# Prologue rework: new order of the VectorE work for the first batches, and filler matmuls that keep TensorE's clock up until the main loop is under way

A Trainium2 kernel in raw Bass, reviewed for correctness before it was run.

## The reference

~~~python
import numpy as np
import jax
import jax.numpy as jnp
def _softmax(x, axis=-1):
    return jax.nn.softmax(x, axis=axis)
def _gelu(x):
    return jax.nn.gelu(x, approximate=True)
def _silu(x):
    return jax.nn.silu(x)
def _sigmoid(x):
    return jax.nn.sigmoid(x)
def _layernorm(x, axis=-1, eps=1e-05):
    m = jnp.mean(x, axis=axis, keepdims=True)
    v = jnp.var(x, axis=axis, keepdims=True)
    return (x - m) / jnp.sqrt(v + eps)
def _scatter_add(tgt, idx, src, axis=0):
    return tgt.at[idx].add(src)
def _segment_sum(src, seg, n):
    return jax.ops.segment_sum(src, seg, n)
kernel_name = 'mk_seq_preln_d2_jaxref_r8_5a2305'
def setup_inputs(seed: int=0):
    np.random.seed(seed)
    _w = jnp.asarray
    def _L0_attn_setup():
        import jax, jax.numpy as jnp
        import numpy as np
        NUM_HEADS = 16
        LAMBDA = 0.1
        HADAMARD_SCALE = 0.05
        ROPE_BASE = 10000.0
        def _rope(t):
            hd = t.shape[-1]
            S = t.shape[2]
            half = hd // 2
            inv_freq = 1.0 / ROPE_BASE ** (jnp.arange(half, dtype=jnp.float32) / half)
            ang = jnp.arange(S, dtype=jnp.float32)[:, None] * inv_freq[None, :]
            cos = jnp.cos(ang).astype(t.dtype)
            sin = jnp.sin(ang).astype(t.dtype)
            t1, t2 = (t[..., :half], t[..., half:])
            return jnp.concatenate([t1 * cos - t2 * sin, t2 * cos + t1 * sin], axis=-1)
        def _rotate_half(t):
            half = t.shape[-1] // 2
            return jnp.concatenate([-t[..., half:], t[..., :half]], axis=-1)
        key = jax.random.key(seed)
        ks = jax.random.split(key, 6)
        B, S, D = (2, 256, 128)
        scale = 1.0 / np.sqrt(D).astype(np.float32)
        x = jax.random.normal(ks[0], (B, S, D), jnp.float32)
        Wq = jax.random.normal(ks[1], (D, D), jnp.float32) * scale
        Wk = jax.random.normal(ks[2], (D, D), jnp.float32) * scale
        Wv = jax.random.normal(ks[3], (D, D), jnp.float32) * scale
        Wo = jax.random.normal(ks[4], (D, D), jnp.float32) * scale
        gate_w = jax.random.normal(ks[5], (D // NUM_HEADS,), jnp.float32) * 0.01
        return {'x': x, 'Wq': Wq, 'Wk': Wk, 'Wv': Wv, 'Wo': Wo, 'gate_w': gate_w}
    _L0_attn_in = _L0_attn_setup()
    def _L0_ffn_setup():
        import jax, jax.numpy as jnp
        import numpy as np
        HIDDEN = 128
        INTER = 512
        key = jax.random.key(seed)
        k1, k2, k3, k4, k5 = jax.random.split(key, 5)
        hidden_states = jax.random.normal(k1, (4, 256, HIDDEN), dtype=jnp.float32)
        W1 = jax.random.normal(k2, (HIDDEN, INTER), dtype=jnp.float32) * (1.0 / np.sqrt(HIDDEN))
        b1 = jax.random.normal(k3, (INTER,), dtype=jnp.float32) * 0.02
        W2 = jax.random.normal(k4, (INTER, HIDDEN), dtype=jnp.float32) * (1.0 / np.sqrt(INTER))
        b2 = jax.random.normal(k5, (HIDDEN,), dtype=jnp.float32) * 0.02
        return {'hidden_states': hidden_states, 'W1': W1, 'b1': b1, 'W2': W2, 'b2': b2}
    _L0_ffn_in = _L0_ffn_setup()
    def _L1_attn_setup():
        import jax, jax.numpy as jnp
        import numpy as np
        import math
        H = 16
        EPS = 1e-05
        key = jax.random.key(seed)
        ks = jax.random.split(key, 4)
        B, T, D = (2, 256, 128)
        s = 1.0 / math.sqrt(D)
        return {'x': jax.random.normal(ks[0], (B, T, D), dtype=jnp.float32), 'ln_g': jnp.ones((D,), jnp.float32), 'ln_b': jnp.zeros((D,), jnp.float32), 'Wq': jax.random.normal(ks[1], (D, D), jnp.float32) * s, 'bq': jnp.zeros((D,), jnp.float32), 'Wk': jax.random.normal(ks[2], (D, D), jnp.float32) * s, 'bk': jnp.zeros((D,), jnp.float32), 'Wv': jax.random.normal(ks[3], (D, D), jnp.float32) * s, 'bv': jnp.zeros((D,), jnp.float32)}
    _L1_attn_in = _L1_attn_setup()
    def _L1_ffn_setup():
        import jax, jax.numpy as jnp
        import numpy as np
        DIM = 128
        HIDDEN = 384
        SCALE = 1.0 / 127.0
        def _dequant(w_int, dtype):
            return w_int.astype(dtype) * jnp.asarray(SCALE, dtype)
        key = jax.random.key(seed)
        k_x, k_g, k_u, k_d = jax.random.split(key, 4)
        x = jax.random.normal(k_x, (4, 256, DIM), dtype=jnp.float32)
        w_gate = jax.random.randint(k_g, (HIDDEN, DIM), -127, 128, dtype=jnp.int32)
        w_up = jax.random.randint(k_u, (HIDDEN, DIM), -127, 128, dtype=jnp.int32)
        w_down = jax.random.randint(k_d, (DIM, HIDDEN), -127, 128, dtype=jnp.int32)
        return {'x': x, 'w_gate': w_gate, 'w_up': w_up, 'w_down': w_down}
    _L1_ffn_in = _L1_ffn_setup()
    _d = {'L0_attn_x': _L0_attn_in['x'], 'L0_attn_Wq': _L0_attn_in['Wq'], 'L0_attn_Wk': _L0_attn_in['Wk'], 'L0_attn_Wv': _L0_attn_in['Wv'], 'L0_attn_Wo': _L0_attn_in['Wo'], 'L0_attn_gate_w': _L0_attn_in['gate_w'], 'L0_ffn_W1': _L0_ffn_in['W1'], 'L0_ffn_b1': _L0_ffn_in['b1'], 'L0_ffn_W2': _L0_ffn_in['W2'], 'L0_ffn_b2': _L0_ffn_in['b2'], 'L1_attn_ln_g': _L1_attn_in['ln_g'], 'L1_attn_ln_b': _L1_attn_in['ln_b'], 'L1_attn_Wq': _L1_attn_in['Wq'], 'L1_attn_bq': _L1_attn_in['bq'], 'L1_attn_Wk': _L1_attn_in['Wk'], 'L1_attn_bk': _L1_attn_in['bk'], 'L1_attn_Wv': _L1_attn_in['Wv'], 'L1_attn_bv': _L1_attn_in['bv'], 'L1_ffn_w_gate': _L1_ffn_in['w_gate'], 'L1_ffn_w_up': _L1_ffn_in['w_up'], 'L1_ffn_w_down': _L1_ffn_in['w_down']}
    _x0 = _d['L0_attn_x']
    _d['L0_attn_x'] = jax.random.normal(jax.random.fold_in(jax.random.key(seed), 1), (8, 256, 128), dtype=_x0.dtype)
    del _x0
    return _d
def reference(L0_attn_x, L0_attn_Wq, L0_attn_Wk, L0_attn_Wv, L0_attn_Wo, L0_attn_gate_w, L0_ffn_W1, L0_ffn_b1, L0_ffn_W2, L0_ffn_b2, L1_attn_ln_g, L1_attn_ln_b, L1_attn_Wq, L1_attn_bq, L1_attn_Wk, L1_attn_bk, L1_attn_Wv, L1_attn_bv, L1_ffn_w_gate, L1_ffn_w_up, L1_ffn_w_down):
    def _L0_attn_ref(x, Wq, Wk, Wv, Wo, gate_w):
        import jax, jax.numpy as jnp
        import numpy as np
        NUM_HEADS = 16
        LAMBDA = 0.1
        HADAMARD_SCALE = 0.05
        ROPE_BASE = 10000.0
        def _rope(t):
            hd = t.shape[-1]
            S = t.shape[2]
            half = hd // 2
            inv_freq = 1.0 / ROPE_BASE ** (jnp.arange(half, dtype=jnp.float32) / half)
            ang = jnp.arange(S, dtype=jnp.float32)[:, None] * inv_freq[None, :]
            cos = jnp.cos(ang).astype(t.dtype)
            sin = jnp.sin(ang).astype(t.dtype)
            t1, t2 = (t[..., :half], t[..., half:])
            return jnp.concatenate([t1 * cos - t2 * sin, t2 * cos + t1 * sin], axis=-1)
        def _rotate_half(t):
            half = t.shape[-1] // 2
            return jnp.concatenate([-t[..., half:], t[..., :half]], axis=-1)
        B, S, D = x.shape
        H = NUM_HEADS
        hd = D // H
        def heads(W):
            return (x @ W.T).reshape(B, S, H, hd).transpose(0, 2, 1, 3)
        Q = _rope(heads(Wq))
        K = _rope(heads(Wk))
        V = heads(Wv)
        causal = jnp.tril(jnp.ones((S, S), dtype=bool))
        inv_sqrt_d = 1.0 / jnp.sqrt(jnp.asarray(hd, x.dtype))
        def attend(q, k):
            s = (jnp.einsum('bhsd,bhtd->bhst', q, k) + LAMBDA * jnp.einsum('bhsd,bhtd->bhst', q * q, k * k)) * inv_sqrt_d
            s = jnp.where(causal, s, jnp.asarray(-1000000000.0, s.dtype))
            a = jax.nn.softmax(s, axis=-1)
            return jnp.einsum('bhst,bhtd->bhsd', a, V)
        out1 = attend(Q, K)
        out2 = attend(_rotate_half(Q), _rotate_half(K))
        out = 0.5 * (out1 + out2) + HADAMARD_SCALE * (out1 * out2) * gate_w
        out = out.transpose(0, 2, 1, 3).reshape(B, S, D)
        return out @ Wo.T
    def _L0_ffn_ref(hidden_states, W1, b1, W2, b2):
        import jax, jax.numpy as jnp
        import numpy as np
        HIDDEN = 128
        INTER = 512
        h = jax.nn.relu(jnp.einsum('bsh,hi->bsi', hidden_states, W1) + b1)
        return jnp.einsum('bsi,ih->bsh', h, W2) + b2
    def _L1_attn_ref(x, ln_g, ln_b, Wq, bq, Wk, bk, Wv, bv):
        import jax, jax.numpy as jnp
        import numpy as np
        import math
        H = 16
        EPS = 1e-05
        B, T, D = x.shape
        mu = jnp.mean(x, axis=-1, keepdims=True)
        var = jnp.mean(jnp.square(x - mu), axis=-1, keepdims=True)
        xn = (x - mu) * jax.lax.rsqrt(var + EPS) * ln_g + ln_b
        q = (xn @ Wq + bq).reshape(B, T, H, D // H)
        k = (xn @ Wk + bk).reshape(B, T, H, D // H)
        v = (xn @ Wv + bv).reshape(B, T, H, D // H)
        scale = 1.0 / math.sqrt(D // H)
        attn = jnp.einsum('bnhd,bmhd->bnmh', q, k) * scale
        w = jax.nn.softmax(attn, axis=2)
        y = jnp.einsum('bnmh,bmhd->bnhd', w, v).reshape(B, T, D)
        return y
    def _L1_ffn_ref(x, w_gate, w_up, w_down):
        import jax, jax.numpy as jnp
        import numpy as np
        DIM = 128
        HIDDEN = 384
        SCALE = 1.0 / 127.0
        def _dequant(w_int, dtype):
            return w_int.astype(dtype) * jnp.asarray(SCALE, dtype)
        wg = _dequant(w_gate, x.dtype)
        wu = _dequant(w_up, x.dtype)
        wd = _dequant(w_down, x.dtype)
        gate = jnp.einsum('bsd,hd->bsh', x, wg)
        up = jnp.einsum('bsd,hd->bsh', x, wu)
        h = jax.nn.silu(gate) * up
        return jnp.einsum('bsh,dh->bsd', h, wd)
    x = L0_attn_x
    x = x + _L0_attn_ref(_layernorm(x, axis=-1), L0_attn_Wq, L0_attn_Wk, L0_attn_Wv, L0_attn_Wo, L0_attn_gate_w)
    x = x + _L0_ffn_ref(_layernorm(x, axis=-1), L0_ffn_W1, L0_ffn_b1, L0_ffn_W2, L0_ffn_b2)
    x = x + _L1_attn_ref(_layernorm(x, axis=-1), L1_attn_ln_g, L1_attn_ln_b, L1_attn_Wq, L1_attn_bq, L1_attn_Wk, L1_attn_bk, L1_attn_Wv, L1_attn_bv)
    x = x + _L1_ffn_ref(_layernorm(x, axis=-1), L1_ffn_w_gate, L1_ffn_w_up, L1_ffn_w_down)
    return x
_drawn_inputs = setup_inputs
def setup_inputs(seed=0):
    import zlib
    import numpy as np
    out = dict(_drawn_inputs(seed))
    spreads = {'L1_attn_ln_g': (1.0, 0.2),
     'L1_attn_ln_b': (0.0, 0.1),
     'L1_attn_bq': (0.0, 0.56),
     'L1_attn_bk': (0.0, 2.0),
     'L1_attn_bv': (0.0, 0.1)}
    factors = {'L0_attn_gate_w': 200.0, 'L0_ffn_b1': 3.307}
    for name, (base, spread) in spreads.items():
        noise = np.random.default_rng([zlib.crc32(name.encode()), seed]).standard_normal(out[name].shape)
        drawn = base * np.exp(spread * noise) if base else spread * noise
        out[name] = jnp.asarray(drawn.astype(out[name].dtype))
    for name, factor in factors.items():
        out[name] = (out[name] * factor).astype(out[name].dtype)
    return out
~~~

## The kernel before

This version passed the check below.

Parts that the change does not touch are left out, as marked.

~~~python
from contextlib import ExitStack
import numpy as np
import concourse.bass as bass
from concourse import mybir
ALU = mybir.AluOpType
ACT = mybir.ActivationFunctionType
AX = mybir.AxisListType
F32 = mybir.dt.float32
F16 = mybir.dt.float16
BF16 = mybir.dt.bfloat16
I32 = mybir.dt.int32
U32 = mybir.dt.uint32
P = 128
B, S, D = 8, 256, 128
H, HD = 16, 8
TPB = S // P
INTER = 512
NI = INTER // P
HIDDEN = 384
NG = HIDDEN // P
HC = H // 2
LAM = 0.1
HADAMARD = 0.05
EPS = 1e-5
TWO_ONES = 0x3C003C00
SCALE = 1.0 / 127.0
SHRINK = 2.0 ** -7
DSCALE = 0.5 * SCALE * SCALE * SCALE / (SHRINK * SHRINK)
QSCALE = 1.0 / float(np.sqrt(HD))
MROW = 96
RING = 8
ORDER = tuple((n // B, n % B) for n in range(2 * B))
NPH = len(ORDER)
PV = (6, 10, 14)
EARLY = 3
WARM = 20
STEP = ({"oT0": (1, 4), "norm_o": (1, 5), "zg": (1, 6), "z": (1, 7), "zT": (1, 9), "wo": (1, 10), "add_wo": (1, 11),
# ... lines 38 to 45 left out
STEP_OF = {(0, B - 1): {"xT2": (3, 7), "copy_xT2": (3, 8), "q1": (4, 7), "qk1": (4, 7), "copy_q1": (4, 8), "copy_k1": (4, 8),
# ... lines 47 to 57 left out
BANK = {"oT0": 6, "wo": 7, "xT1": 7, "h0": 7, "h1": 7, "f": 6, "xT2": 6, "qk1": 6,
        "oT1": 6, "xT3": 7, "gu0": 7, "gu1": 7, "gu2": 7, "dn": 7}
BANK_OF = {(1, B - 3): {**BANK, "gu1": 2},
           (1, B - 2): {"oT1": 6, "xT3": 2, "gu0": 7, "gu1": 2, "gu2": 4, "dn": 2},
           (1, B - 1): {"oT1": 7, "xT3": 3, "gu0": 0, "gu1": 1, "gu2": 3, "dn": 5}}
LAST_T = (3, 4, 0, 1)
BUSY = {5: 7, 9: 2, 11: 4}
STAGE_A = {3: dict(bn=None, norm=None, xT=-8, q=-6, k=-5, v=-3, rot_q=-4, rot_k=-3, sq_q=-4, sq_k=-2, hi=-1, lo=0),
# ... lines 66 to 69 left out
POOL_LOW = (2, 3, 4, 5)
A_BANK = {3: (6, 6, 7, 6), 4: (6, 6, 7, 6), 5: (6, 7, 6, 7), 6: (6, 6, 7, 6), 7: (6, 6, 7, 6)}
LOADS = {(L, b): (L * B + b - 2, "mid") for L in range(2) for b in range(B) if (L, b) > (0, 1)}
# ... lines 73 to 108 left out
def program(nc, x, w0, tab, small, w1, wint, ident, masks, out):
    with ExitStack() as ctx:
        def sb(name, shape, dt=F32):
            return ctx.enter_context(nc.sbuf_tensor(name, shape, dt))
        def sem(name):
            return ctx.enter_context(nc.semaphore(name))
        scr = [nc.dram_tensor("scr0", [B, 2, 4, P, S], F16, kind="Internal").ap(),
               nc.dram_tensor("scr1", [B, 2, 2, P, S], F16, kind="Internal").ap()]
        NS = [4, 2]
        xs = sb("xs", [P, B * TPB, D])
        W0 = sb("W0", [P, 6 * D + INTER + NI * D])
        TAB = sb("TAB", [P, 2, 2 * S])
        SM = sb("SM", [P, 4 * D + NI + 5])
        W1 = sb("W1", [P, 3 * D])
        WI = sb("WI", [P, 3 * HIDDEN], I32)
        IDF = sb("IDF", [P, P])
        MSF = sb("MSF", [P, 2, P])
        JUNK = sb("JUNK", [P, 3, 3, P], BF16)
        WGU = sb("WGU", [P, 2 * HIDDEN], F16)
        WD = sb("WD", [P, NG, D])
        WDH = sb("WDH", [P, NG, D], F16)
# ... lines 130 to 135 left out
        EPSC = sb("EPSC", [P, 3, TPB])
        NMN = sb("NMN", [P, 4, 2, TPB])
        ZO = sb("ZO", [P, 3])
        STAT = sb("STAT", [P, 4, 2, TPB, 6])
        MV = sb("MV", [P, 4, 2, TPB, 2])
        VE = sb("VE", [P, 4, 2, TPB])
        RS = sb("RS", [P, 4, 2, TPB])
        HOLD = sb("HOLD", [P, 8])
        HELD = sb("HELD", [P, H])
        HELN = sb("HELN", [P, 4, 2])
        XN = [[sb(f"XN{n}{p}", [P, TPB, D]) for p in range(2)] for n in range(4)]
        XT = [[sb(f"XT{n}{p}", [P, S]) for p in range(2)] for n in range(3)]
        XHL = [sb(f"XHL{p}", [P, 2, S], F16) for p in range(2)]
        TQ = [sb(f"TQ{p}", [P, 2, 2 * S]) for p in range(2)]
        QR = [sb(f"QR{p}", [P, 2, 2, S]) for p in range(2)]
        PR = [sb(f"PR{p}", [P, 2, 4, S], F16) for p in range(2)]
        QR1 = [sb(f"QR1{p}", [P, 2, S]) for p in range(2)]
        PR1 = [sb(f"PR1{p}", [P, 2, 2, S], F16) for p in range(2)]
        VA = sb("VA", [P, B * TPB, D])
        VP = [sb(f"VP{p}", [P, TPB, H * 32]) for p in range(2)]
        QS = [sb(f"QS{p}", [P, H, S], F16) for p in range(2)]
        KS = [sb(f"KS{p}", [P, H, S], F16) for p in range(2)]
        PB = sb("PB", [P, RING, 2 * S])
        NM = [sb(f"NM{p}", [P, H, 2]) for p in range(2)]
        MT = [[sb(f"MT{p}{c}", [HC * TPB, P], F16) for c in range(2)] for p in range(2)]
        OT = [[sb(f"OT{p}{c}", [P, S]) for c in range(2)] for p in range(2)]
        REC = sb("REC", [P, 16, 2])
        Y = sb("Y", [P, TPB * D])
        ZG = sb("ZG", [P, TPB * D])
        Z = sb("Z", [P, TPB * D])
        ZT = sb("ZT", [P, S])
        HR = sb("HR", [P, NI, S])
        TH = [sb(f"TH{j}", [P, S]) for j in range(NG)]
        GA = [sb(f"GA{j}", [P, S]) for j in range(2)]
        HG = [sb(f"HG{p}", [P, NG, S]) for p in range(2)]
        HGL = sb("HGL", [P, 2, NG, S], F16)
        bank = [ctx.enter_context(nc.psum_tensor(f"bank{n}", [P, 512], F32)) for n in range(8)]
        SB_, TB_, VB_ = bank[0:3], bank[3:5], bank[5]
        place, used = bank_uses()
        s_x = [sem(f"x_loaded_{n}") for n in range(4)]
        s_id, s_wqk, s_wv, s_tab = sem("identity_loaded"), sem("w0_qk_loaded"), sem("w0_v_loaded"), sem("rope_tables_loaded")
# ... lines 177 to 179 left out
        s_warm = sem("operand_cleared")
        s_fill = [sem(f"bank{k}_filled") for k in range(8)]
        s_free = [sem(f"bank{k}_emptied") for k in range(8)]
        s_init = [sem(f"stacks_cleared_{p}") for p in range(2)]
        s_ones = [sem(f"stack_ones_{p}") for p in range(2)]
# ... lines 185 to 218 left out
        def emptied(name, b):
            k, n = place[name, b]
            return s_free[k], n
        def empties(name, b):
            return s_free[place[name, b][0]], 1
        def psum(name, b):
            return bank[place[name, b][0]]
        def xt_(b):
            return xs[:, b * TPB:(b + 1) * TPB, :]
# ... lines 228 to 453 left out
        def _(act):
# ... lines 455 to 492 left out
            def scored(i, s):
                return bank[LAST_T[s % 4]] if i == NPH - 1 else TB_[s % 2]
            def exp(i, s):
                act.wait_ge(s_t, H * i + s + 1)
# ... lines 497 to 561 left out
                            act.activation(TH[j][:, :], psum(f"gu{j}", b)[:, 0:S], ACT.Tanh, scale=0.5 * SCALE / SHRINK).then_inc(s_th, 1)
                    for b, a in STAGE_A.items():
                        if a["xT"] == H * i + s:
                            copy_xt(b)
                        for n, step in enumerate(("sq_q", "sq_k")):
                            if a[step] == H * i + s:
                                square(b, n)
                        if a["v"] == H * i + s:
                            copy_v(b)
                        if a["hi"] == H * i + s:
                            for n in range(2):
                                high(b, n)
        @block.vector
        def _(dve):
            dve.memset(JUNK[:, 0:2], 0.0).then_inc(s_warm, 1)
            for k in range(2):
                dve.memset(ZO[:, k:k + 1], float(k)).then_inc(s_zo, 1)
            dve.memset(ZO[:, 2:3].bitcast(U32), TWO_ONES).then_inc(s_zo, 1)
            dve.memset(QS[1][:, :].bitcast(U32), 0).then_inc(s_init[1], 1)
            def held(k):
                dve.memset(HOLD[:, k:k + 1], 0.0)
            def variance(n, b):
                p, chain = b % 2, s_stat[n]
                for t in range(TPB):
                    dve.bn_stats(STAT[:, n, p, t], xs[:, b * TPB + t]).then_inc(chain, 1)
                dve.wait_ge(chain, TPB * (b + 1))
                held(n)
                for t in range(TPB):
                    ins = dve.bn_aggr(MV[:, n, p, t], STAT[:, n, p, t])
                ins.then_inc(s_var[n], 1)
            def normalise(b):
                p = b % 2
                dve.wait_ge(s_rstd[0], 2 * b + 2)
                for t in range(TPB):
                    ins = dve.tensor_scalar(XN[0][p][:, t], xs[:, b * TPB + t], MV[:, 0, p, t, 0:1], RS[:, 0, p, t:t + 1],
                                            ALU.subtract, ALU.mult)
                ins.then_inc(s_xd, 1)
            def normalise3(b):
                p = b % 2
                dve.wait_ge(s_rstd[3], 2 * b + 2)
                for t in range(TPB):
                    ins = dve.tensor_scalar(XN[3][p][:, t], xs[:, b * TPB + t], MV[:, 3, p, t, 0:1], RS[:, 3, p, t:t + 1],
                                            ALU.subtract, ALU.mult)
                ins.then_inc(s_xn[3], 1)
            def product(b, n):
                p, name = b % 2, "qk"[n]
                dve.wait_ge(*filled(name, b))
                dve.tensor_tensor(TQ[p][:, n], psum(name, b)[:, :], TAB[:, n], ALU.mult).then_inc(*empties(name, b))
            def low(b, n):
                p = b % 2
                dve.wait_ge(s_hi, 2 * b + n + 1)
                dve.tensor_tensor(PR[p][:, n, 2:4], QR[p][:, n], PR[p][:, n, 0:2], ALU.subtract).then_inc(s_lo, 1)
            dve.wait_ge(s_x[0], 16)
            variance(0, 0)
            dve.memset(KS[1][0:MROW, 0:HC].bitcast(U32), 0)
            normalise(0)
            dve.wait_ge(s_x[1], 16)
            variance(0, 1)
            dve.memset(KS[1][0:MROW, HC:H].bitcast(U32), 0).then_inc(s_init[1], 1)
            normalise(1)
            dve.wait_ge(s_tab, 16)
            product(0, 0)
            product(0, 1)
            dve.wait_ge(s_x[2], 16)
            variance(0, 2)
            low(0, 0)
            low(0, 1)
            product(1, 0)
            product(1, 1)
            normalise(2)
            low(1, 0)
            low(1, 1)
            variance(0, 3)
            for n in range(2):
                product(2, n)
            dve.wait_ge(s_msf, 16)
            def maximum(i, s):
                g = H * i + s
                m, o = NM[i % 2], SB_[g % 3]
                dve.wait_ge(s_s, g + 1)
                if ORDER[i][0] == 0:
                    dve.tensor_tensor_reduce(JUNK[:, g % 3, 0], o[:, 0:P], MSF[:, 1], -1.0, 3e38, ALU.add, ALU.min,
                                             accum_out=m[:, s, 0:1])
                    dve.tensor_tensor_reduce(JUNK[:, g % 3, 1:3], o[:, P:3 * P].rearrange("q (n k) -> q n k", n=2), MSF[:, :], -1.0,
                                             3e38, ALU.add, ALU.min, accum_out=m[:, s, 1:2]).then_inc(s_mx, 1)
                else:
                    dve.tensor_reduce(m[:, s, 0:2], o[:, :].rearrange("q (n k) -> q n k", n=2), AX.X, ALU.max,
                                      negate=True).then_inc(s_mx, 1)
            def norm_o(L, c):
                o = psum(f"oT{L}", c)[:, :].rearrange("q (n r) -> q n r", r=32)
                dve.wait_ge(*filled(f"oT{L}", c))
                dve.reciprocal(REC[:, :, :], o[:, :, 16:18]).then_inc(s_rec[L], 1)
                dve.wait_ge(s_rec[L], c + 1)
                dve.tensor_tensor(Y[:, :].rearrange("q (n e d) -> q n e d", e=2, d=HD),
                                  o[:, :, 0:16].rearrange("q n (e d) -> q n e d", e=2),
                                  REC[:, :, :].rearrange("q n (e o) -> q n e o", o=1).to_broadcast([P, 16, 2, HD]),
                                  ALU.mult).then_inc(*empties(f"oT{L}", c))
            def add_stream(name, c):
                dve.wait_ge(*filled(name, c))
                dve.tensor_tensor(xt_(c), xt_(c), halves(psum(name, c)), ALU.add).then_inc(*empties(name, c))
            def add_scaled(c):
                dve.wait_ge(*filled("dn", c))
                dve.scalar_tensor_tensor(out=xt_(c), in0=halves(psum("dn", c)), scalar=DSCALE, in1=xt_(c),
                                         op0=ALU.mult, op1=ALU.add).then_inc(*empties("dn", c))
            def hidden(c, j):
                m = psum(f"gu{j}", c)
                dve.wait_ge(s_th, NG * c + j + 1)
                dve.scalar_tensor_tensor(out=GA[j % 2][:, :], in0=TH[j][:, :], scalar=1.0, in1=m[:, 0:S],
                                         op0=ALU.add, op1=ALU.mult).then_inc(s_ga, 1)
                dve.wait_ge(s_ga, NG * c + j + 1)
                dve.tensor_tensor(HG[c % 2][:, j], GA[j % 2][:, :], m[:, S:2 * S], ALU.mult).then_inc(*empties(f"gu{j}", c))
            for i in range(-1, NPH + 2):
                for s in range(H):
                    if i + 1 < NPH:
                        maximum(i + 1, s)
                    for L in range(2):
                        for b in due(L, "norm_o", i, s):
                            norm_o(L, b)
                    for b in due(0, "z", i, s):
                        dve.wait_ge(s_zg, b + 1)
                        dve.scalar_tensor_tensor(out=Z[:, :], in0=ZG[:, :], scalar=1.0, in1=Y[:, :],
                                                 op0=ALU.add, op1=ALU.mult).then_inc(s_z, 1)
                    for b in due(1, "res_v", i, s):
                        dve.wait_ge(s_bv, b + 1)
                        dve.wait_ge(*emptied("oT1", b))
                        dve.tensor_tensor(xt_(b), xt_(b), halves(Y), ALU.add).then_inc(s_res, 1)
                    for b in due(1, "bn3", i, s):
                        dve.wait_ge(s_res, b + 1)
                        held(7)
                        variance(3, b)
                    for b in due(1, "norm3_v", i, s):
                        normalise3(b)
                    for b in due(0, "add_f", i, s):
                        dve.wait_ge(s_xb, b + 1)
                        add_stream("f", b)
                    for b in due(0, "add_wo", i, s):
                        add_stream("wo", b)
                        dve.wait_ge(*emptied("wo", b))
                        held(5)
                        variance(1, b)
                    for b in due(0, "bn2", i, s):
                        dve.wait_ge(*emptied("f", b))
                        held(6)
                        variance(2, b)
                    for b in due(1, "lo3", i, s):
                        dve.wait_ge(s_xhi, b + 1)
                        dve.tensor_tensor(XHL[b % 2][:, 1], psum("xT3", b)[:, 0:S], XHL[b % 2][:, 0],
                                          ALU.subtract).then_inc(*empties("xT3", b))
                    for j in range(NG):
                        for b in due(1, f"hidden{j}", i, s):
                            hidden(b, j)
                    for b in due(1, "add_dn", i, s):
                        add_scaled(b)
                    for b, a in STAGE_A.items():
                        if a["bn"] == H * i + s:
                            if b == 4:
                                dve.wait_ge(s_x[3], 16)
                            variance(0, b)
                        for n in range(2):
                            if a["qk"[n]] == H * i + s:
                                product(b, n)
                        if a["lo"] == H * i + s and b not in POOL_LOW:
                            for n in range(2):
                                low(b, n)
                    if i == 0 and s == 4:
                        dve.wait_ge(s_sm, 16)
                        dve.tensor_scalar(bqs_col, bq_col, QSCALE, None, ALU.mult).then_inc(s_prep, 1)
                        dve.tensor_scalar(gate_row, gate_row, HADAMARD, None, ALU.mult).then_inc(s_prep, 1)
                    if i == 4 and s == 2:
                        dve.wait_ge(s_wi, 16)
                        dve.tensor_scalar(WGU[:, :], WI[:, 0:2 * HIDDEN], SHRINK, None, ALU.mult).then_inc(s_wprep, 1)
                    if i == 4 and s == 5:
                        down = WI[:, 2 * HIDDEN:].rearrange("p (n d) -> p n d", n=NG)
                        dve.tensor_copy(WD[:, :, :], down).then_inc(s_wprep, 1)
                        dve.tensor_copy(WDH[:, :, :], down).then_inc(s_wprep, 1)
        @block.tensor
        def _(pe):
            count = [0] * 8
            def into(name, b):
                k, n = place[name, b]
                count[k] += 1
                assert count[k] == n, (name, b)
                if n > 1:
                    pe.wait_ge(s_free[k], n - 1)
                return bank[k]
            def fills(name, b):
                return s_fill[place[name, b][0]], 1
            def norm_t(name, n, b):
                m = into(name, b)
                for t in range(TPB):
                    ins = pe.transpose(m[:, t * P:(t + 1) * P], XN[n][b % 2][:, t], IDF[:, :])
                ins.then_inc(*fills(name, b))
            def norm_t0(b):
                if b < EARLY:
                    pe.wait_ge(s_xd, b + 1)
                else:
                    pe.wait_ge(s_xn[0], b + 1 - EARLY)
                norm_t("xT0", 0, b)
            def project(b, n):
                pe.wait_ge(*emptied("xT0", b))
                m = into("qk"[n], b)
                for half, w in enumerate(((wq, wrq), (wk, wrk))[n]):
                    ins = pe.matmul(m[:, half * S:(half + 1) * S], w, XT[0][b % 2][:, :], start=True, stop=True)
                ins.then_inc(*fills("qk"[n], b))
            def project_v(b):
                m = into("v0", b)
                for t in range(TPB):
                    ins = pe.matmul(m[:, t * D:(t + 1) * D], XT[0][b % 2][:, t * P:(t + 1) * P], wv, start=True, stop=True)
                ins.then_inc(*fills("v0", b))
            pe.wait_ge(s_warm, 1)
            for _ in range(WARM):
                pe.matmul(bank[7][:, 0:S], JUNK[:, 0, 0], JUNK[:, 1, 0:2].rearrange("q n k -> q (n k)"), start=True, stop=True)
            pe.wait_ge(s_id, 16)
            norm_t0(0)
            pe.wait_ge(s_wqk, 16)
            for b in range(EARLY):
                for n in range(2):
                    project(b, n)
                if b + 1 < EARLY:
                    norm_t0(b + 1)
                if b == 0:
                    pe.wait_ge(s_wv, 16)
                project_v(b)
            for k in range(3):
                pe.wait_ge(s_free[k], used[k])
            def scores(i, s):
                (L, b), g = ORDER[i], H * i + s
                p = b % 2
                if s % HC == 0:
                    pe.wait_ge(s_st[L][p][s // HC], 64 * (b // 2 + 1) + 16 * L)
                if g >= 3:
                    pe.wait_ge(s_mx, g - 2)
                q, k, o = QS[p][0:MROW, s], KS[p][0:MROW, s], SB_[g % 3]
                if L == 0:
                    pe.matmul(o[:, 0:P], q[:, 0:P], k[:, 0:P], start=True, stop=True)
                    ins = pe.matmul(o[:, P:3 * P], q[:, P:2 * P], k[:, :], start=True, stop=True)
                else:
                    pe.matmul(o[:, 0:S], q[:, 0:P], k[:, :], start=True, stop=True)
                    ins = pe.matmul(o[:, S:2 * S], q[:, P:2 * P], k[:, :], start=True, stop=True)
                ins.then_inc(s_s, 1)
            def max_rows(i, c, m):
                pe.wait_ge(s_mx, H * i + HC * (c + 1))
                cs = slice(HC * c, HC * (c + 1))
                pe.transpose(m[0:HC * TPB, 0:P], NM[i % 2][:, cs].rearrange("q h t -> q (h t)"),
                             IDF[:, :]).then_inc(*fills(f"mr{c}", i))
            def shifted(i, s):
                (L, b), g = ORDER[i], H * i + s
                if s % HC == 0:
                    pe.wait_ge(s_mi[s // HC], 16 * (i + 1))
                o = TB_[s % 2]
                if i == NPH - 1:
                    o = bank[LAST_T[s % 4]]
                    if s in (2, 3):
                        pe.wait_ge(s_mx, H * NPH)
                    else:
                        pe.wait_ge(s_e, g - 1 if s < 2 else g - 3)
                elif g >= 2:
                    pe.wait_ge(s_e, g - 1)
                q, k = QS[b % 2][:, s], KS[b % 2][:, s]
                pe.matmul(o[:, 0:S], k[:, 0:P], q[:, :], start=True, stop=True)
                if L == 0:
                    ins = pe.matmul(o[:, S:S + P], k[:, P:2 * P], q[:, P:2 * P], start=True, stop=True)
                else:
                    ins = pe.matmul(o[:, S:2 * S], k[:, P:2 * P], q[:, :], start=True, stop=True)
                ins.then_inc(s_t, 1)
            def pv(i, g):
                L, b = ORDER[i]
                if L == 0:
                    pe.wait_ge(s_cut, HC * b + 2 * g + 2)
                else:
                    pe.wait_ge(s_e, H * i + 4 * g + 4)
                if g == 0:
                    pe.wait_ge(s_vp, i + 1)
                if g % 2 == 0 and 2 * i + g // 2 > 0:
                    pe.wait_ge(s_o, 2 * i + g // 2)
                for kt in range(TPB):
                    for j in range(4):
                        s = 4 * g + j
                        v = VP[i % 2][:, kt, 32 * (8 * (g // 2) + 2 * j + g % 2):][:, 0:32]
                        pr = PB[:, s % RING]
                        if L == 0 and kt == 1:
                            o, pr = VB_[32 * j:32 * j + 32, P:S], pr[:, S:S + P]
                        else:
                            o, pr = VB_[32 * j:32 * j + 32, 0:S], pr[:, kt * S:(kt + 1) * S]
                        ins = pe.matmul(o, v, pr, start=(g % 2 == 0 and kt == 0), stop=True, skip_group_check=True)
                ins.then_inc(s_pv, 1)
            def turn_o(L, c):
# ... lines 849 to 860 left out
            def project_o(c):
                pe.wait_ge(*emptied("mr0", when(0, c) + 2))
                m = into("wo", c)
                for t in range(TPB):
                    ins = pe.matmul(m[:, t * D:(t + 1) * D], ZT[:, t * P:(t + 1) * P], wo, start=True, stop=True)
                ins.then_inc(*fills("wo", c))
            def ffn0_in(c, h):
                pe.wait_ge(*emptied("xT1", c))
                m = into(f"h{h}", c)
                for j in range(2):
                    n = 2 * h + j
                    ins = pe.matmul(m[:, j * S:(j + 1) * S], wi1[:, n * P:(n + 1) * P], XT[1][c % 2][:, :],
                                    start=True, stop=True)
                ins.then_inc(*fills(f"h{h}", c))
            def ffn0_out(c, h):
                if h == 0:
                    m = into("f", c)
                else:
                    pe.wait_ge(*emptied("h1", c))
                    m = psum("f", c)
                for t in range(TPB):
                    for n in (2 * h, 2 * h + 1):
                        ins = pe.matmul(m[:, t * D:(t + 1) * D], HR[:, n, t * P:(t + 1) * P], wi2[:, n],
                                        start=(t == 0 and n == 0), stop=(n == NI - 1), skip_group_check=True)
                if h == 1:
                    ins.then_inc(*fills("f", c))
            def project1(c, n):
                if n == 0:
                    pe.wait_ge(*emptied("xT2", c))
                    m = into("qk1", c)
                else:
                    m = psum("qk1", c)
                ins = pe.matmul(m[:, n * S:(n + 1) * S], W1[:, n * D:(n + 1) * D], XT[2][c % 2][:, :], start=True, stop=True)
                if n == 1:
                    ins.then_inc(*fills("qk1", c))
            def project1_v(c, m):
                pe.wait_ge(*emptied("xT2", c))
                for t in range(TPB):
                    pe.matmul(m[:, S + t * D:S + (t + 1) * D], XT[2][c % 2][:, t * P:(t + 1) * P], W1[:, 2 * D:3 * D],
                              start=True, stop=True)
            def ffn1_in(c, j):
                if j == 0:
                    pe.wait_ge(*emptied("xT3", c))
                if c >= B - 3:
                    pe.wait_ge(s_mx, H * NPH)
                if place[f"gu{j}", c][0] in LAST_T:
                    pe.wait_ge(s_e, H * NPH)
                m = into(f"gu{j}", c)
                for n in range(2):
                    w = WGU[:, n * HIDDEN + j * P:n * HIDDEN + (j + 1) * P]
                    for k in range(2):
                        ins = pe.matmul(m[:, n * S:(n + 1) * S], w, XHL[c % 2][:, k], start=(k == 0), stop=(k == 1))
                ins.then_inc(*fills(f"gu{j}", c))
            def ffn1_out(c, ns):
                m = into("dn", c) if 0 in ns else psum("dn", c)
                for n in ns:
                    if c < B - 3:
                        pe.wait_ge(s_hgl, NG * c + n + 1)
                        parts, w = [HGL[:, k, n] for k in range(2)], WDH[:, n]
                    else:
                        pe.wait_ge(*emptied(f"gu{n}", c))
                        parts, w = [HG[c % 2][:, n]], WD[:, n]
                    for t in range(TPB):
                        for k, part in enumerate(parts):
                            ins = pe.matmul(m[:, t * D:(t + 1) * D], part[:, t * P:(t + 1) * P], w,
                                            start=(t + n + k == 0), stop=(n == NG - 1), skip_group_check=True)
                if NG - 1 in ns:
                    ins.then_inc(*fills("dn", c))
            def keep_busy(n):
                pe.wait_ge(*emptied("oT1", B - 2))
                for _ in range(n):
                    pe.matmul(bank[6][:, 0:S], JUNK[:, 0, 0], JUNK[:, 1, 0:2].rearrange("q n k -> q (n k)"), start=True, stop=True)
            for i in range(-1, NPH + 2):
                if i == 0:
                    for k in range(3, 6):
                        pe.wait_ge(s_free[k], used[k])
                    pe.wait_ge(s_sm, 16)
                    pe.wait_ge(s_x[3], 16)
                if i == 1:
                    pe.wait_ge(s_w0, 16)
                if i == 2:
                    pe.wait_ge(s_w1, 16)
                if i == B - 1:
                    pe.wait_ge(s_wprep, 3)
                for s in range(H):
                    if i + 1 < NPH:
                        scores(i + 1, s)
                    if 0 <= i < NPH:
                        shifted(i, s)
                    if s == last_pv_slot(i) and 0 <= i - 1 < NPH:
                        pv(i - 1, 3)
                    if s == m1_slot(i) and 0 <= i < NPH:
                        m = into("mr1", i)
                        for b in due(0, "v1", i, s):
                            project1_v(b, m)
                        max_rows(i, 1, m)
                    if s in PV and 0 <= i < NPH:
                        pv(i, PV.index(s))
                    if s == m0_slot(i) and i + 1 < NPH:
                        m = into("mr0", i + 1)
                        for b in due(0, "zT", i, s):
                            turn_z(b, m)
                        max_rows(i + 1, 0, m)
                    for L in range(2):
                        for b in due(L, f"oT{L}", i, s):
                            turn_o(L, b)
                    for b in due(0, "wo", i, s):
                        project_o(b)
                    for b in due(0, "xT1", i, s):
                        pe.wait_ge(s_xn[1], b + 1)
                        norm_t("xT1", 1, b)
                    for h in range(2):
                        for b in due(0, f"h{h}", i, s):
                            ffn0_in(b, h)
                    for h, name in enumerate(("fa", "f")):
                        for b in due(0, name, i, s):
                            ffn0_out(b, h)
                    for b in due(0, "xT2", i, s):
                        pe.wait_ge(s_xn[2], b + 1)
                        norm_t("xT2", 2, b)
                    for n, name in enumerate(("q1", "qk1")):
                        for b in due(0, name, i, s):
                            project1(b, n)
                    for j in range(NG):
                        for b in due(1, f"gu{j}", i, s):
                            ffn1_in(b, j)
                    for b in due(1, "dn01", i, s):
                        ffn1_out(b, (0, 1))
                    for b in due(1, "dn", i, s):
                        ffn1_out(b, (2,) if b == B - 2 else range(NG))
                    if i == NPH:
                        keep_busy(BUSY.get(s, 0))
                    for b in due(1, "xT3", i, s):
                        pe.wait_ge(s_xn[3], b + 1)
                        norm_t("xT3", 3, b)
                    for b, a in STAGE_A.items():
                        if a["xT"] == H * i + s:
                            norm_t0(b)
                        for n in range(2):
                            if a["qk"[n]] == H * i + s:
                                project(b, n)
                        if a["v"] == H * i + s:
                            project_v(b)
def _program_inputs(inputs):
    a = {k: np.asarray(v) for k, v in inputs.items()}
    heads = np.array([head_of_slot(s) for s in range(H)])
    feat = (np.arange(HD)[:, None] + HD * heads[None, :]).reshape(-1)
    rot = ((np.arange(HD)[:, None] + HD // 2) % HD + HD * heads[None, :]).reshape(-1)
    half = HD // 2
    inv = (1.0 / 10000.0 ** (np.arange(half, dtype=np.float32) / np.float32(half))).astype(np.float32)
    ang = np.arange(S, dtype=np.float32)[:, None] * inv[None, :]
    j = np.arange(P) // H
    cos = np.cos(ang).astype(np.float32).T[j % half]
    sin = np.sin(ang).astype(np.float32).T[j % half] * np.where(j < half, -1, 1).astype(np.float32)[:, None]
    qs = np.float32(QSCALE)
    tab = np.stack([np.concatenate([cos * qs, sin * qs], 1), np.concatenate([cos, sin], 1)], 1)
    c = np.ascontiguousarray
    w0 = np.concatenate([a["L0_attn_Wq"][feat].T, a["L0_attn_Wq"][rot].T, a["L0_attn_Wk"][feat].T,
                         a["L0_attn_Wk"][rot].T, a["L0_attn_Wv"].T, a["L0_attn_Wo"].T, a["L0_ffn_W1"],
                         a["L0_ffn_W2"].reshape(NI, P, D).transpose(1, 0, 2).reshape(P, NI * D)], 1)
    def rows(v):
        return np.broadcast_to(v[None, :], (P, D))
    def col(v):
        return v.reshape(-1, P).T
    small = np.concatenate([rows(np.tile(a["L0_attn_gate_w"], H)), rows(a["L0_ffn_b2"]), rows(a["L1_attn_bv"]),
                            rows(a["L1_attn_bv"]), col(a["L0_ffn_b1"]), col(a["L1_attn_ln_g"]), col(a["L1_attn_ln_b"]),
                            col(a["L1_attn_bq"][feat]), col(a["L1_attn_bk"][feat]), col(a["L1_attn_bk"][feat])], 1)
    w1 = np.concatenate([a["L1_attn_Wq"][:, feat], a["L1_attn_Wk"][:, feat], a["L1_attn_Wv"]], 1)
    wint = np.concatenate([a["L1_ffn_w_gate"].T, a["L1_ffn_w_up"].T,
                           a["L1_ffn_w_down"].T.reshape(NG, P, D).transpose(1, 0, 2).reshape(P, NG * D)], 1)
    upper = np.triu(np.ones((P, P), np.float32), 1) * np.float32(-1e30)
    masks = np.stack([np.zeros((P, P), np.float32), upper], 1)
    return {"x": c(a["L0_attn_x"]), "w0": c(w0), "tab": c(tab), "small": c(small), "w1": c(w1), "wint": c(wint),
            "ident": np.eye(P, dtype=np.float32), "masks": c(masks)}
def kernel(**inputs):
    from concourse import bacc
    from concourse.bass_utils import run_bass_kernel_spmd
    nc = bacc.Bacc("TRN2", target_bir_lowering=False, num_devices=1)
    arrays = _program_inputs(inputs)
    args = {n: nc.dram_tensor(f"in_{n}", v.shape, mybir.dt.from_np(v.dtype), kind="ExternalInput").ap()
            for n, v in arrays.items()}
    out = nc.dram_tensor("out_x", (B, S, D), F32, kind="ExternalOutput").ap()
    program(nc, *args.values(), out)
    r = run_bass_kernel_spmd(nc, [{f"in_{n}": v for n, v in arrays.items()}], core_ids=[0])
    return r.results[0]["out_x"]
~~~

## The change

The prologue leaves TensorE idle in places, so its clock gate can drop back before the score matmuls start. The change puts the throwaway matmul into a helper, `useless(m, n)`, and issues it in three more places: in the early batch loop, after that loop, and in every slot of trip `i == -1`. It also interleaves `product`, `low`, `normalise` and `variance` of batches 0 to 3 on VectorE, so that other engines get their inputs earlier. The results of the filler matmuls are never read; they go to PSUM banks that are idle at that time.

~~~diff
--- before.py
+++ after.py
@@ -620,19 +620,19 @@
             dve.memset(KS[1][0:MROW, HC:H].bitcast(U32), 0).then_inc(s_init[1], 1)
             normalise(1)
             dve.wait_ge(s_tab, 16)
             product(0, 0)
-            product(0, 1)
             dve.wait_ge(s_x[2], 16)
             variance(0, 2)
+            product(0, 1)
             low(0, 0)
+            product(1, 0)
             low(0, 1)
-            product(1, 0)
+            normalise(2)
             product(1, 1)
-            normalise(2)
+            variance(0, 3)
             low(1, 0)
             low(1, 1)
-            variance(0, 3)
             for n in range(2):
                 product(2, n)
             dve.wait_ge(s_msf, 16)
             def maximum(i, s):
@@ -767,22 +767,28 @@
                 m = into("v0", b)
                 for t in range(TPB):
                     ins = pe.matmul(m[:, t * D:(t + 1) * D], XT[0][b % 2][:, t * P:(t + 1) * P], wv, start=True, stop=True)
                 ins.then_inc(*fills("v0", b))
+            def useless(m, n):
+                for _ in range(n):
+                    pe.matmul(m[:, 0:S], JUNK[:, 0, 0], JUNK[:, 1, 0:2].rearrange("q n k -> q (n k)"), start=True, stop=True)
             pe.wait_ge(s_warm, 1)
-            for _ in range(WARM):
-                pe.matmul(bank[7][:, 0:S], JUNK[:, 0, 0], JUNK[:, 1, 0:2].rearrange("q n k -> q (n k)"), start=True, stop=True)
+            useless(bank[7], WARM)
             pe.wait_ge(s_id, 16)
             norm_t0(0)
             pe.wait_ge(s_wqk, 16)
             for b in range(EARLY):
                 for n in range(2):
                     project(b, n)
+                if b == 1:
+                    useless(bank[7], 10)
                 if b + 1 < EARLY:
                     norm_t0(b + 1)
                 if b == 0:
                     pe.wait_ge(s_wv, 16)
                 project_v(b)
+            pe.wait_ge(s_free[5], used[5])
+            useless(bank[5], 10)
             for k in range(3):
                 pe.wait_ge(s_free[k], used[k])
             def scores(i, s):
                 (L, b), g = ORDER[i], H * i + s
@@ -927,10 +933,9 @@
                 if NG - 1 in ns:
                     ins.then_inc(*fills("dn", c))
             def keep_busy(n):
                 pe.wait_ge(*emptied("oT1", B - 2))
-                for _ in range(n):
-                    pe.matmul(bank[6][:, 0:S], JUNK[:, 0, 0], JUNK[:, 1, 0:2].rearrange("q n k -> q (n k)"), start=True, stop=True)
+                useless(bank[6], n)
             for i in range(-1, NPH + 2):
                 if i == 0:
                     for k in range(3, 6):
                         pe.wait_ge(s_free[k], used[k])
@@ -980,8 +985,10 @@
                         norm_t("xT2", 2, b)
                     for n, name in enumerate(("q1", "qk1")):
                         for b in due(0, name, i, s):
                             project1(b, n)
+                    if i == -1:
+                        useless(bank[5], 2)
                     for j in range(NG):
                         for b in due(1, f"gu{j}", i, s):
                             ffn1_in(b, j)
                     for b in due(1, "dn01", i, s):
~~~

## The check

The check is the build for the chip, then a run in the instruction-level simulator with its race detector on. The run must end, and the outputs must be finite and agree with the reference within bounds. The ways it can end:

A. it passes
B. a data race: two accesses to the same memory (SBUF, PSUM or DRAM) that nothing orders, a PSUM bank conflict among them
C. a semaphore race: a wait that different increments can meet, or an increment or clear that is not ordered with a wait and can change what the wait sees
D. deadlock or hang: instructions wait on each other for ever, whether the build finds the cycle, the simulator stops, or the run times out
E. NaN or inf turns up in an output or on the way
F. wrong values: finite, but they differ from the reference by more than the check allows
G. a read of memory that was never written or still holds another tile's data, or an access out of bounds
H. the build refuses the kernel: no space, an operand or instruction that the hardware rules do not allow, or a check of the builder such as low-precision accumulation
I. the chip stops the program with an error

## The review, before the run

**Filler operands in SBUF (highest risk).** `useless` reads `JUNK[:, 0, 0]` as stationary and `JUNK[:, 1, 0:2]` as moving operand. `JUNK` is not a constant. VectorE clears it once, and then `maximum` uses it as the discarded elementwise output for every layer-0 score. It writes `JUNK[:, g % 3, 0]` and `JUNK[:, g % 3, 1:3]`.

The old uses were ordered:
- The warm-up waits on `s_warm` and precedes `scores(0, 0)` on TensorE, on which the first `maximum` waits.
- `keep_busy` runs at `i == NPH`, when all layer-0 maxima are long done.
- The new fillers in and after the early batch loop also precede `scores(0, 0)`, so they are ordered too.

The new `if i == -1: useless(bank[5], 2)` is different. In that trip VectorE runs `maximum(0, s)`, and `ORDER[0]` is `(0, 0)`, so the JUNK-writing branch is taken.

Take s = 0. TensorE issues `scores(0, 0)`, whose last matmul does `ins.then_inc(s_s, 1)`, and then the two fillers, which read `JUNK[:, 0, 0]`. VectorE passes `dve.wait_ge(s_s, g + 1)` with value 1 and writes `JUNK[:, 0, 0]`. The increment is on the score matmul ahead of the fillers, so it says nothing about their reads. The fillers carry no increment.

Take s = 1. `maximum(0, 1)` writes `JUNK[:, 1, 0]` and `JUNK[:, 1, 1:3]` while the fillers of that slot read `JUNK[:, 1, 0:2]`.

For s >= 3 the back edge in `scores` is `pe.wait_ge(s_mx, g - 2)`, which proves maximum s-3 finished. That wait alone leaves maxima s-2, s-1 and s unordered with slot s's fillers. Their indices mod 3 cover 0, 1 and 2, so a conflict exists in every later slot that has no further wait on `s_mx` ahead of its fillers. The rotation by 3 protects the maxima's writes from one another, not from a TensorE reader. The filler values are irrelevant, but the accesses still race.

**Bank 5.** After the early loop, `pe.wait_ge(s_free[5], used[5])` precedes the writes, so its readers are finished. During `i == -1` no `pv` runs (`0 <= i`). The first `pv` comes later on the same engine with `start=True`, so filler data is overwritten. Even overflow from products of masked 1e30 values would be discarded. Safe.

**Bank 7 at b == 1.** No wait guards it. The table from `bank_uses()` for batches 0 to 2 is not shown. If an early tile lives in bank 7 and is still being read, this is a second conflict of the same kind. Fillers bypass `into`, so the use counts stay right.

**Filler shape and start flags.** Output is 128 x 256 fp32 in one bank, with bf16 operands and `start=True, stop=True`. This is the form already built in the warm-up. Legal.

**VectorE reorder.**
- The order of b within each `variance` and `normalise` chain is unchanged, so `TPB * (b + 1)` and `2 * b + 2` still count correctly.
- `normalise(2)` overwrites `XN[0][0]` after `product(0, 0)`, whose fill follows `norm_t0(0)` on TensorE. Safe.
- `variance(0, 2)` overwrites `MV[:, 0, 0]` after `normalise(0)`, also ordered through that fill.
- `variance(0, 3)` follows `normalise(2)` as before, and its x load is covered by `s_x[2]` as before.
- `product(2, n)` reuses `TQ[0]` after both `low(0, n)`, as before.

**Deadlock.** `product(1, 0)` now precedes `low(0, 1)`. It needs `project(1, 0)`, which does not depend on `low`. `normalise(2)` now precedes `product(1, 1)`. That would hang only if the hidden code producing `s_rstd` waits, directly or through another engine, for `product(1, 1)` or later VectorE work before batch 2's rstd. This is unlikely, but no shown line closes it.

**Semaphores and numerics.** No increment is added or removed. The arithmetic on real data is unchanged.

Least trust: `useless(bank[5], 2)` at `i == -1`, reading `JUNK` against `maximum`.

A 4%, B 88%, C 1%, D 4%, E 1%, F 1%, G 0.5%, H 0.5%, I 0%

Forecast: B

## The result

The version failed with a data race.

~~~text
RaceCondition: Single-core race (core 0)
WRITE(JUNK) without proper synchronization with prior op READ(JUNK) which is PE instruction #76, but this WRITE is only synchronized with PE instructions through #66.
Prior Instruction I-3731 :  PE Matmult out=[dt.float32@bank5_set:[[512, 128], [1, 256]]] in=[dt.bfloat16@JUNK_set+384:[[1152, 128], [1, 256]], dt.bfloat16@JUNK_set:[[1152, 128], [1, 128]]] start_tensor_calc=True stop_tensor_calc=True tile_size=(128, 128) tile_position=(0, 0) 
Current Instruction I-2481 : DVE TENSOR_TENSOR_REDUCE_ADD_MIN wait:S[scores]>=1 out=[dt.bfloat16@JUNK_set:[[1152, 128], [1, 128]], dt.float32@NM0_set:[[32, 128], [1, 1]]] in=[dt.float32@bank0_set:[[512, 128], [1, 128]], dt.float32@MSF_set+128:[[256, 128], [1, 128]], 300000000000000000000000000000000000000, -1] isa_opcode=174 verify=True op_name=TENSOR_TENSOR_REDUCE_ADD_MIN rd1_en=True subdim=0 shape=CustomDveShape.TTSS imm2=0.0 row=1 perf_max=0 stateful=False 
~~~

## The repair

A later version passed the same check. Against the failing version:

~~~diff
--- before.py
+++ after.py
@@ -118,18 +118,19 @@
         xs = sb("xs", [P, B * TPB, D])
         W0 = sb("W0", [P, 6 * D + INTER + NI * D])
         TAB = sb("TAB", [P, 2, 2 * S])
         SM = sb("SM", [P, 4 * D + NI + 5])
         W1 = sb("W1", [P, 3 * D])
         WI = sb("WI", [P, 3 * HIDDEN], I32)
         IDF = sb("IDF", [P, P])
         MSF = sb("MSF", [P, 2, P])
         JUNK = sb("JUNK", [P, 3, 3, P], BF16)
+        HEAT = sb("HEAT", [P, 3 * P], BF16)
         WGU = sb("WGU", [P, 2 * HIDDEN], F16)
         WD = sb("WD", [P, NG, D])
         WDH = sb("WDH", [P, NG, D], F16)
         wq, wrq, wk, wrk, wv, wo = [W0[:, n * D:(n + 1) * D] for n in range(6)]
         wi1 = W0[:, 6 * D:6 * D + INTER]
         wi2 = W0[:, 6 * D + INTER:].rearrange("p (n d) -> p n d", n=NI)
         gate_row, b2_row, bv_row = [SM[:, n * D:(n + 1) * D] for n in range(3)]
         b1_col = SM[:, 4 * D:4 * D + NI]
         g_col, b_col, bq_col, bk_col, bqs_col = [SM[:, 4 * D + NI + n:4 * D + NI + n + 1] for n in range(5)]
@@ -567,19 +568,19 @@
                             if a[step] == H * i + s:
                                 square(b, n)
                         if a["v"] == H * i + s:
                             copy_v(b)
                         if a["hi"] == H * i + s:
                             for n in range(2):
                                 high(b, n)
         @block.vector
         def _(dve):
-            dve.memset(JUNK[:, 0:2], 0.0).then_inc(s_warm, 1)
+            dve.memset(HEAT[:, :], 0.0).then_inc(s_warm, 1)
             for k in range(2):
                 dve.memset(ZO[:, k:k + 1], float(k)).then_inc(s_zo, 1)
             dve.memset(ZO[:, 2:3].bitcast(U32), TWO_ONES).then_inc(s_zo, 1)
             dve.memset(QS[1][:, :].bitcast(U32), 0).then_inc(s_init[1], 1)
             def held(k):
                 dve.memset(HOLD[:, k:k + 1], 0.0)
             def variance(n, b):
                 p, chain = b % 2, s_stat[n]
                 for t in range(TPB):
@@ -764,19 +765,19 @@
                     ins = pe.matmul(m[:, half * S:(half + 1) * S], w, XT[0][b % 2][:, :], start=True, stop=True)
                 ins.then_inc(*fills("qk"[n], b))
             def project_v(b):
                 m = into("v0", b)
                 for t in range(TPB):
                     ins = pe.matmul(m[:, t * D:(t + 1) * D], XT[0][b % 2][:, t * P:(t + 1) * P], wv, start=True, stop=True)
                 ins.then_inc(*fills("v0", b))
             def useless(m, n):
                 for _ in range(n):
-                    pe.matmul(m[:, 0:S], JUNK[:, 0, 0], JUNK[:, 1, 0:2].rearrange("q n k -> q (n k)"), start=True, stop=True)
+                    pe.matmul(m[:, 0:S], HEAT[:, 0:P], HEAT[:, P:3 * P], start=True, stop=True)
             pe.wait_ge(s_warm, 1)
             useless(bank[7], WARM)
             pe.wait_ge(s_id, 16)
             norm_t0(0)
             pe.wait_ge(s_wqk, 16)
             for b in range(EARLY):
                 for n in range(2):
                     project(b, n)
                 if b == 1:
~~~

## Which parts matter

Each of these was run through the same check:

- only the part of the repair at lines 127 to 127 (from `WGU = sb("WGU", [P, 2 * HIDDEN], F16)`) of the failing version: failed with a data race, as before
- the repair without its part at lines 576 to 576 (from `dve.memset(JUNK[:, 0:2], 0.0).then_inc(s_warm, 1)`) of the failing version: read memory that it had not written, or went out of bounds ("RuntimeError: Attempt to read data for sbuf tensor HEAT (id: 15) accessed memory that's uninitialized")
- the repair without its part at lines 773 to 773 (from `pe.matmul(m[:, 0:S], JUNK[:, 0, 0], JUNK[:, 1, 0:2].rearrange("q n k -`) of the failing version: read memory that it had not written, or went out of bounds ("RuntimeError: Attempt to read data for sbuf tensor JUNK (id: 14) accessed memory that's uninitialized")

## Why

`JUNK` has two roles. VectorE clears `JUNK[:, 0:2]` once and raises `s_warm`. After that, the layer-0 branch of `maximum` uses the tensor as a discarded elementwise output, writing `JUNK[:, g % 3, 0]` and `JUNK[:, g % 3, 1:3]`. The helper `useless` reads `JUNK[:, 0, 0]` as stationary operand and `JUNK[:, 1, 0:2]` as moving operand.

The change puts `useless(bank[5], 2)` into every slot of trip `i == -1`. In that trip VectorE runs `maximum(0, s)`, and `ORDER[0]` is `(0, 0)`, so the branch that writes `JUNK` is taken.

The message can be matched to the code:
- The write waits for `S[scores]>=1`. `dve.wait_ge(s_s, g + 1)` gives that value only for g = 0, so this is `maximum(0, 0)`. It reads `bank0`, writes `NM0`, and writes `JUNK` at offset 0, which is `JUNK[:, 0, 0]`.
- The read is a matmul into `bank5` with operands `JUNK_set+384` (3 x 128, so `JUNK[:, 1, 0:2]`) and `JUNK_set` at offset 0. The overlap is the stationary operand.
- The write is ordered only after PE instructions through #66. The increment it waits for sits on the last matmul of `scores(0, 0)`. A filler issued after that matmul is not covered, and the fillers carry no increment of their own.

Assume that #66 is that score matmul, that only matmuls are numbered, and that nothing else is due in slots 0 to 2. Then the two fillers of slot 0 are #67 and #68. Slots 1 and 2 add two score matmuls and two fillers each, which ends at #76, the second filler of slot 2. TensorE may run that far ahead because `scores` waits on `s_mx` only from `if g >= 3`. The step tables are partly left out, so this count is an inference.

The other fillers are ordered. Those in the early loop and just after it precede `scores(0, 0)` on TensorE, as the old warm-up did. `keep_busy` runs at `i == NPH`, after the layer-0 maxima.

The repair separates the two roles. `HEAT = sb("HEAT", [P, 3 * P], BF16)` is a new tensor, `dve.memset(HEAT[:, :], 0.0).then_inc(s_warm, 1)` clears it, and `useless` reads `HEAT[:, 0:P]` and `HEAT[:, P:3 * P]`. The one shown writer of `HEAT` is that memset, and `pe.wait_ge(s_warm, 1)` precedes every filler. `JUNK` no longer has a reader in the code shown. This removes the conflict rather than silencing the check.

The part runs show how the lines depend on each other. The declaration alone leaves the race. Without the new memset, `HEAT` is read unwritten. Without the new matmul operands, `JUNK` is read unwritten, because its clearing is gone. The matmul operands are what take the reader off `JUNK`; the declaration and the memset make that legal.

The VectorE reordering, `useless(bank[7], 10)`, `pe.wait_ge(s_free[5], used[5])` and the bank-5 destinations stay unchanged in the passing version, so they are not the fault. The tool stopped at its first report. The same argument covers the later slots of trip -1, but no run lists those conflicts. Keeping the `JUNK` operands and adding a semaphore from the fillers to `maximum` was not run.

## On a chip

Probably no harm to the output. By the code, VectorE's elementwise result in `JUNK` is discarded, and the filler product in bank 5 is overwritten by the first `pv` matmuls, issued with `start=True`, so a torn operand changes only a value nobody reads. The Trainium skill's "Trainium Architecture — The Big Picture" calls unsynchronised access to the same memory a real hazard; the harmlessness here rests on the code alone and was not run on a chip.

## The review in hindsight

The review named the cause and the right letter. The deciding step was to treat the fillers' operand as a live buffer: "`JUNK` is not a constant." It then set the position of the increment against the position of the fillers: "The increment is on the score matmul ahead of the fillers, so it says nothing about their reads."

It also separated the new use at `i == -1` from the older and earlier ones, which are ordered. The version before, which passed with the warm-up and `keep_busy` reading `JUNK`, supports this for the older uses. The repair does not test the separation, since it changes the operand at every filler site.

One point was incomplete. For s = 0 it considered only the two fillers of that same slot. `scores` has no `s_mx` wait until `g >= 3`, so TensorE can issue the fillers of slots 0 to 2 before the first maximum. The reported distance from #66 to #76 fits that run-ahead better than a neighbour in the same slot.

Its two remaining doubts, bank 7 at `b == 1` and `normalise(2)` ahead of `product(1, 1)`, rested on lines left out above. Both are unchanged in the passing version.

## What to carry to other kernels

When a helper is called from a new place, check its operands again as well as its destination: a scratch tensor that one engine fills with discarded results is not a constant for another engine that reads it. A semaphore increment on a matmul covers that matmul and the matmuls before it, because TensorE completes matmuls in program order; it says nothing about an instruction added behind it. Give filler work its own tensor, written once and read behind a wait for that write, and move the operand and its initialisation together: two part runs failed on unwritten memory when only one of them moved.
